# Patch embedding, WKV layer, attention and a top-2 mixture of eight experts

A Trainium2 kernel in raw Bass, and a series of changes to it. Each change is traced through the code, then its result is given.

Every engine but `sp` walks the same list of steps, `STEPS`, for a patch embedding, a WKV layer with its feed-forward, and an attention layer over pairs of images. The expert phase then gathers tokens in `MT` = 25 lists of 128, runs each list through one expert and scatter-adds the result into `out`. Each PSUM result is a job that `PLACE` assigns to one of eight banks in order. `full` waits on `bank_full` for a finished job, `freed` marks its evacuation, and `taken` or `begin` wait on `bank_free`. Many SBUF buffers are double, and named semaphores order the engines wherever no bank does.

## The inputs

The reference program's inputs, by name, type and shape:

~~~text
x: float32 [32, 3, 96, 96]
L0_tok_W: float32 [192, 768]
L0_tok_b: float32 [192]
L0_attn_ln1_w: float32 [192]
L0_attn_ln1_b: float32 [192]
L0_attn_ln2_w: float32 [192]
L0_attn_ln2_b: float32 [192]
L0_attn_decay: float32 [192]
L0_attn_first: float32 [192]
L0_attn_Wk_a: float32 [192, 192]
L0_attn_Wv_a: float32 [192, 192]
L0_attn_Wr_a: float32 [192, 192]
L0_attn_Wo_a: float32 [192, 192]
L0_attn_Wk_f: float32 [768, 192]
L0_attn_Wv_f: float32 [192, 768]
L0_attn_Wr_f: float32 [192, 192]
L0_ffn_norm1_w: float32 [192]
L0_ffn_norm1_b: float32 [192]
L0_ffn_qkv_w: float32 [576, 192]
L0_ffn_qkv_b: float32 [576]
L0_ffn_proj_w: float32 [192, 192]
L0_ffn_proj_b: float32 [192]
L0_ffn_norm2_w: float32 [192]
L0_ffn_norm2_b: float32 [192]
L0_ffn_w_gate: float32 [192, 8]
L0_ffn_W1: float32 [8, 192, 768]
L0_ffn_b1: float32 [8, 768]
L0_ffn_W2: float32 [8, 768, 192]
L0_ffn_b2: float32 [8, 192]
~~~

## The kernel

This version passes the check below. Parts that the changes do not touch are left out, as marked.

~~~python
from contextlib import ExitStack
import concourse.bass as bass
from concourse import mybir
F32 = mybir.dt.float32
I32 = mybir.dt.int32
U32 = mybir.dt.uint32
ALU = mybir.AluOpType
ACT = mybir.ActivationFunctionType
AX = mybir.AxisListType
B, NT, C = 32, 36, 192
TOK = B * NT
PD = 768
KP = PD // 128
G = 4
GI = B // G
GT = GI * NT
T = 96
GTILES = GT // T
TILES = TOK // T
C1 = C - 128
HID = 768
HB = HID // 128
NH, HD = 12, 16
HS = 3
NS = NH // HS
E = 8
MT = (2 * TOK + E * 127) // 128
EPS = 1e-5
FAR = -1e38
CI = 16
IC = CI + CI // 2
PITCH = NT + 1
WL = IC * PITCH + 1
WS = WL + 1
WN = IC * NT
CONST = [("ident", 128), ("iota", 128), ("before", T), ("ones", T), ("head0", 8), ("head1", 4),
         ("slab", C), ("slot", MT + 1), ("token", TILES), ("spare", 1), ("keep", E * TILES),
         ("tile", TILES), ("power", 6)]
CHAN = ["ln1_w", "ln1_b", "ln2_w", "ln2_b", "n1_w", "n1_b", "n2_w", "n2_b", "decay", "first",
        "q_b", "k_b", "v_b"]
def offsets(parts):
    at, out = 0, {}
    for name, n in parts:
        out[name] = (at, n)
        at += n
    return out, at
CAT, CN = offsets(CONST)
VAT = {name: 2 * i for i, name in enumerate(CHAN)}
def schedule():
    def front(g):
        return [("tok", g), ("stats", "a", g), ("apply", "a", g), ("turn", "a", g), ("kvr", g)]
    def ffn(g, h):
        return [[("wo", g), ("stats", "2", g)], [("wo", h), ("stats", "2", h)],
                [("apply", "2", g), ("turn", "2", g)], [("kf", g)],
                [("apply", "2", h), ("turn", "2", h)], [("rv", g)], [("kf", h)], [("stats", "b", g)],
                [("rv", h)], [("stats", "b", h)]]
    def keys(g):
        return [[("apply", "b", g)], [("turn", "b", g), ("qk", g)], [("spread", g)]]
    def attention(g):
        pairs = range(GI // 2 * g, GI // 2 * (g + 1))
        out = [[("score", pairs[0])]]
        for p in pairs[1:]:
            out.append([("score", p), ("value", p - 1)])
        out.append([("value", pairs[-1])])
        return out
    def back(g):
        return [[("proj", g), ("stats", "g", g)], [("apply", "g", g), ("turn", "g", g), ("logits", g)]]
    def weave(*lists):
        out, n = [], max(len(x) for x in lists)
        at = [0] * len(lists)
        for i in range(n):
            for k, x in enumerate(lists):
                while at[k] < (i + 1) * len(x) / n:
                    out += x[at[k]]
                    at[k] += 1
        return out
    def wkv(c):
        return [[("wkv", c, i)] for i in range(WKV_PARTS)]
# ... lines 79 to 87 left out
WKV_PARTS = 7
def jobs_of(step):
# ... lines 90 to 103 left out
    if kind == "qk":
        return [(n, x, b) for n in ("q", "k") for b in range(2)]
    if kind == "score":
        return [("s", x), ("v", x)]
    if kind == "value":
        return [("pt", x), ("pv", x), ("ot", x)]
    if kind == "proj":
        return [("proj", t) for t in tiles]
    if kind == "logits":
        return [("lg", x)]
    return []
def moe_jobs():
    out = [("rank",), ("gturn",), ("list",)] + [("b2", t) for t in range(TILES)]
    out += [("xt", 0), ("xt", 1), ("h", 0, 0), ("h", 0, 1)]
    for j in range(MT):
        out += [("ht", j, 0), ("ht", j, 1)]
        if j + 1 < MT:
            out += [("h", j + 1, 0), ("h", j + 1, 1)]
        if j + 2 < MT:
            out.append(("xt", j + 2))
        out.append(("y", j))
    return out
def build(nc, xp, chan, const, tokw, tokb, kvrw, wow, kfw, rfw, vfw, qkvw, projw, projb, gatew,
          w1a, w1b, w2, b2, out):
    STEPS = schedule()
    JOBS = [j for s in STEPS for j in jobs_of(s)] + moe_jobs()
    NBANK = 8
    PLACE = {j: (n % NBANK, n // NBANK) for n, j in enumerate(JOBS)}
    LNS = [s[1:] for s in STEPS if s[0] == "stats"]
    APPLIED = [s[1:] for s in STEPS if s[0] == "apply"]
    TURNED = [s[1:] for s in STEPS if s[0] == "turn"]
    assert LNS and len(set(JOBS)) == len(JOBS)
    ctx = ExitStack()
    with ctx:
        def sb(name, shape, dt=F32):
            return ctx.enter_context(nc.sbuf_tensor(name, shape, dt))
        def sem(name):
            return ctx.enter_context(nc.semaphore(name))
        ARENA = 2 * E * HID + E * HB * C
        arena = sb("arena", [128, ARENA])
        at = [0]
        def carve(n):
            at[0] += n
            assert at[0] <= ARENA
            return arena[:, at[0] - n:at[0]]
        K, KU, V, ER = ([carve(WS) for _ in range(2)] for _ in range(4))
        W, MF, MB, E1F, E1B, E2F, E2B, EVF, EVB = (carve(WS) for _ in range(9))
        P3 = carve(3 * WN)
        Z = [carve(WN) for _ in range(2)]
        TOKW = carve(KP * C)
# ... lines 154 to 157 left out
        XP = patch[:, :].rearrange("p (g k t) -> p g k t", g=G, k=KP)
        KE = [patch[:, i * GI * NH * NT:(i + 1) * GI * NH * NT] for i in range(2)]
        ffn = sb("ffn", [128, HB * GT + GTILES * C + 2 * HID])
        KF = ffn[:, 0:HB * GT].rearrange("p (m t) -> p m t", m=HB)
        TH = ffn[:, HB * GT:HB * GT + GTILES * C].rearrange("p (t c) -> p t c", t=GTILES)
        KFW = ffn[:, HB * GT + GTILES * C:].rearrange("p (b n) -> p b n", b=2)
        KVRW = sb("kvrw", [128, 2, 3 * C])
        WOW = sb("wow", [128, 2, C])
        RFW = sb("rfw", [128, 2, C])
        VFW = sb("vfw", [128, HB, C])
        QKVW = sb("qkvw", [128, 2, 3 * C])
        PROJW = sb("projw", [128, 2, C])
        HTB = KVRW[:, :, :].rearrange("p b n -> p (b n)").rearrange("p (r b t) -> p r b t", r=2, b=2)
        GATEW = sb("gatew", [128, 2, E])
        CH = sb("chans", [128, 2 * len(CHAN)])
        WU = sb("wu", [128, 4])
        CO = sb("consts", [128, CN])
        TOKB = sb("tokb_s", [T, C])
        PROJB = sb("projb_s", [T, C])
        B2 = sb("b2_s", [T, C])
        H = sb("h", [T, TILES, C])
        X = sb("x", [T, TILES, C])
        XH = sb("xh", [T, 2 * GTILES, C])
        HT = sb("ht", [128, 2, 2, GT])
        ST = sb("st", [T, TILES, 6])
        MV = sb("mv", [T, TILES, 2])
        VA = sb("va", [T, G, 2, GTILES])
        RS = sb("rs", [T, G, 2, GTILES])
        QT = sb("qt", [128, 2, 2, GT + 32])
        KT = sb("kt", [128, 2, 2, GT])
        HR = sb("hr", [128, 2, 2, 2 * HS * NT])
        VE = sb("ve", [108, 2, 2 * C])
        S = sb("s", [128, 2, NH * NT])
        MX = sb("mx", [128, 2, NH])
        SUM = sb("sum", [128, 2, NH])
        RI = sb("ri", [128, 2, NH])
        PT = sb("pt", [108, 2, 512])
        O = sb("o", [128, 2, C])
        OT = sb("ot", [128, 2, 2, GT])
        LG = sb("lg", [T, TILES, E])
        TOP = sb("top", [T, TILES, E])
        TIX = sb("tix", [T, TILES, E], U32)
        banks = ctx.enter_context(nc.psum_tensor("banks", [128, NBANK, 512], F32))
# ... lines 201 to 230 left out
        mask_ready = sem("mask_ready")
        gf_ready = sem("gf_ready")
        gm_ready = sem("gm_ready")
        table_ready = sem("table_ready")
        index_ready = sem("index_ready")
        base_stored = sem("base_stored")
        gathered = [sem(f"gathered{i}") for i in range(3)]
        scattered = sem("scattered")
        def full(eng, job):
            b, n = PLACE[job]
            eng.wait_ge(bank_full[b], n + 1)
            return banks[:, b, :]
        def freed(ins, job):
            ins.then_inc(bank_free[PLACE[job][0]], 1)
        def taken(eng, job):
            b, n = PLACE[job]
            eng.wait_ge(bank_free[b], n + 1)
        def const_(name, rows=128):
            a, n = CAT[name]
            return CO[0:rows, a:a + n]
        def chan_(name, b, lo=0, hi=None):
            a = VAT[name] + b
            return CH[lo:(128 if b == 0 else C1) if hi is None else hi, a:a + 1]
        def turned_(eng, kind, g):
            for b in range(2):
                taken(eng, ("turn", kind, g, b))
        class Chain:
            def __init__(self, eng, s):
                self.eng, self.s, self.n = eng, s, 0
            def then(self, ins):
                self.n += 1
                ins.then_inc(self.s, 1)
            def settle(self):
                self.eng.wait_ge(self.s, self.n)
            def step(self, ins):
                self.then(ins)
                self.settle()
        def bc(ap, shape):
            return ap.to_broadcast(shape)
        def here(x):
            return x[:, 1:1 + IC * PITCH].rearrange("p (i t) -> p i t", t=PITCH)[:, :, 0:NT]
        def before(x):
            return x[:, 0:IC * PITCH].rearrange("p (i t) -> p i t", t=PITCH)[:, :, 0:NT]
        def behind(x):
            return x[:, 2:2 + IC * PITCH].rearrange("p (i t) -> p i t", t=PITCH)[:, :, 0:NT]
        def dense(x):
            return x.rearrange("p (i t) -> p i t", t=NT)
        def group_tiles(g):
            return range(GTILES * g, GTILES * (g + 1))
        rat = [0]
        def rcarve(n):
            rat[0] += n
            assert rat[0] <= G * KP * GT
            return patch[0:T, rat[0] - n:rat[0]]
        NC2 = 2 * TILES
        ONEB = rcarve(NC2 * 128).rearrange("p (i b) -> p i b", b=128)
        RT = rcarve(NC2 * 2 * MT).rearrange("p (i a) -> p i a", a=2 * MT)
        GE = rcarve(NC2 * (MT + 1)).rearrange("p (i a) -> p i a", a=MT + 1)
        AA = rcarve(NC2 * MT).rearrange("p (i a) -> p i a", a=MT)
        GM = rcarve(TILES * T).rearrange("p (t k) -> p t k", t=TILES)
        qat = {"q": 0, "k": 0}
        def qcarve(n, where="q"):
            whole = (QT if where == "q" else KT)[:, :, :, :].rearrange("p a b t -> p (a b t)")
            qat[where] += n
            assert qat[where] <= whole.shape[1]
            return whole[:, qat[where] - n:qat[where]]
        M1, M2, M12, GF, TOTC, CUM, SF, TMP = (qcarve(TILES * E)[0:T] for _ in range(8))
        GFT = qcarve(T)[0:T]
        IXF, DD, GG, NE8, TE8, END, BASE, SL, AQ, BB = (qcarve(NC2)[0:T] for _ in range(10))
        CMP = qcarve(E * TILES)[0:T].rearrange("p (e t) -> p e t", e=E)
        EJC = qcarve(MT * E, "k")[0:T].rearrange("p (j e) -> p j e", e=E)
        EJ = qcarve(MT, "k")[0:T]
        assert MT <= 32 and 128 * 9 >= TOK
        fat = [0]
        def fcarve(n):
            fat[0] += n
            assert fat[0] <= ffn.shape[1]
            return ffn[:, fat[0] - n:fat[0]]
        XG = [qcarve(C, "k") for _ in range(3)]
        YG = [S[:, i, 0:C] for i in range(2)]
        XT = [fcarve(256).rearrange("p (b t) -> p b t", b=2) for _ in range(2)]
        LST = fcarve(2 * MT)
        LT2 = fcarve(2 * MT).rearrange("p (a j) -> p a j", a=2)
        IG, IS, EJI = (fcarve(MT).bitcast(I32) for _ in range(3))
        HSB = [fcarve(HID) for _ in range(2)]
        HST = [fcarve(HID) for _ in range(2)]
        xh_dram = nc.dram_tensor("xh_scratch", [TOK, C], F32).ap()
        block = ctx.enter_context(nc.Block())
        @block.sync
        def _(sp):
            def load(name, dst, src):
                sp.dma_start(dst, src).then_inc(loaded[name], 16)
            load("tokw", TOKW, tokw)
            for g in range(G):
                sp.dma_start(XP[:, g], xp[:, g]).then_inc(patch_loaded[g], 16)
                if g == 0:
                    load("tokb", TOKB[:, :], tokb)
                    load("const", CO[:, :], const)
                    load("chan", CH[:, :], chan)
                    load("kvrw", KVRW[:, :, :], kvrw)
            load("wow", WOW[:, :, :], wow)
            load("kfw", KFW, kfw)
            load("rfw", RFW[:, :, :], rfw)
            load("vfw", VFW[:, :, :], vfw)
            load("qkvw", QKVW[:, :, :], qkvw)
            load("projw", PROJW[:, :, :], projw)
            load("projb", PROJB[:, :], projb)
            load("gatew", GATEW[:, :, :], gatew)
            load("b2", B2[:, :], b2)
            full(sp, ("wo", TILES - 1))
            full(sp, ("wo", TILES - GTILES - 1))
            load("w1a", W1A, w1a)
            load("w1b", W1B[0:C1 + 1], w1b)
            load("w2", W2, w2)
            for n, (kind, g) in enumerate(APPLIED):
                if kind == "g":
                    sp.wait_ge(xh_ready, n + 1)
                    sp.dma_start(xh_dram[GT * g:GT * (g + 1), :].rearrange("(t p) c -> p t c", p=T),
                                 XH[:, GTILES * (g % 2):GTILES * (g % 2 + 1), :]).then_inc(xh_stored, 16)
            sp.wait_ge(gm_ready, 1)
            for t in range(TILES):
                taken(sp, ("b2", t))
            sp.dma_start(out[0:TOK, :].rearrange("(t p) c -> p t c", p=T), H[:, :, :]).then_inc(base_stored, 16)
            sp.dma_start(out[TOK:TOK + 128, :], O[:, 0, :]).then_inc(base_stored, 16)
            sp.wait_ge(base_stored, 32)
            sp.wait_ge(scattered, 16 * MT)
        @block.gpsimd
        def _(pool):
            ch = Chain(pool, pool_step)
            for x in (E1F, E1B, E2F, E2B, EVF, EVB):
                ch.then(pool.memset(x, 0.0))
# ... lines 362 to 366 left out
            pool.sem_inc(cleared, 1)
            pool.wait_ge(loaded["const"], 16)
            pool.wait_ge(loaded["projb"], 16)
            nstat = nxb = 0
            for step in STEPS:
                kind, g = step[0], step[-1]
                if kind == "stats":
                    n = 2 if step[1] in "ab" else 1
                    pool.wait_ge(var_ready, nstat + 1)
                    src = VA[:, g, 0:n, :].rearrange("p a t -> p (a t)")
                    dst = RS[:, g, 0:n, :].rearrange("p a t -> p (a t)")
                    pool.tensor_tensor(dst, src, const_("power", T)[:, 0:n * GTILES], ALU.pow).then_inc(rstd_ready, 1)
                    nstat += 1
                if kind == "stats" and step[1] == "2":
                    for t in group_tiles(g):
                        taken(pool, ("wo", t))
                    sl = slice(GTILES * g, GTILES * (g + 1))
                    pool.tensor_tensor(H[:, sl, :], H[:, sl, :], X[:, sl, :], ALU.add).then_inc(hx_ready, 1)
                if kind == "apply" and step[1] == "b":
                    pool.wait_ge(xb_ready, nxb + 1)
                    nxb += 1
                    sl = slice(GTILES * g, GTILES * (g + 1))
                    pool.tensor_tensor(X[:, sl, :], X[:, sl, :], bc(PROJB[:, :].unsqueeze(1), [T, GTILES, C]),
                                       ALU.add).then_inc(xpb_ready, 1)
                if kind == "score":
                    gg, q = divmod(g, GI // 2)
                    turned_(pool, "b", gg)
                    if g >= 2:
                        full(pool, ("v", g - 2))
                    for b in range(2):
                        rows = 128 if b == 0 else C1
                        src = HTB[0:rows, gg % 2, b, 2 * NT * q:2 * NT * (q + 1)].rearrange("p (a t) -> p a t", a=2)
                        dst = HR[0:rows, g % 2, b, :].rearrange("p (a s t) -> p a s t", a=2, s=HS)
                        pool.tensor_copy(dst, bc(src.unsqueeze(2), [rows, 2, HS, NT])).then_inc(hr_ready, 1)
                if kind == "stats" and step[1] == "g":
                    for t in group_tiles(g):
                        taken(pool, ("proj", t))
                    sl = slice(GTILES * g, GTILES * (g + 1))
                    pool.tensor_tensor(H[:, sl, :], H[:, sl, :], X[:, sl, :], ALU.add).then_inc(base_ready, 1)
            pool.wait_ge(index_ready, 1)
            pool.wait_ge(xh_stored, 16 * G)
            def gather(j):
                if j >= 3:
                    full(pool, ("xt", j - 3))
                pool.indirect_dma_start(XG[j % 3], None, xh_dram[:, :],
                                        bass.IndirectOffsetOnAxis(ap=IG[:, j:j + 1], axis=0)).then_inc(gathered[j % 3], 16)
            def scatter(j):
                taken(pool, ("y", j))
                if j == 0:
                    pool.wait_ge(base_stored, 32)
                else:
                    pool.wait_ge(scattered, 16 * j)
                pool.indirect_dma_start(out[:, :], bass.IndirectOffsetOnAxis(ap=IS[:, j:j + 1], axis=0),
                                        YG[j % 2], None, compute_op=ALU.add).then_inc(scattered, 16)
            for j in range(3):
                gather(j)
            for j in range(MT):
                if j + 3 < MT:
                    gather(j + 3)
                scatter(j)
            pool.wait_ge(scattered, 16 * MT)
        @block.scalar
        def _(act):
            ch = Chain(act, act_step)
            A = act.activation
            act.wait_ge(loaded["chan"], 16)
            act.wait_ge(cleared, 1)
            nexp = 0
            affine = {"a": ("ln1_w", "ln1_b"), "2": ("ln2_w", "ln2_b"), "b": ("n1_w", "n1_b"), "g": ("n2_w", "n2_b")}
            for step in STEPS:
# ... lines 437 to 448 left out
                if kind == "kvr":
                    c, half = divmod(g, 2)
                    if g == 0:
                        act.wait_ge(wu_ready, 1)
                    for w in range(3):
                        for b in range(2):
# ... lines 455 to 458 left out
                            src = ps[lo:hi, 0:GT].rearrange("p (i t) -> p i t", t=NT)
                            def dst(x):
                                return here(x)[lo:hi, cols, :]
                            if w == 0:
# ... lines 463 to 469 left out
                if kind == "wkv" and step[2] in EXPS:
                    for what in EXPS[step[2]]:
                        act.wait_ge(diff_ready, nexp + 1)
                        nexp += 1
                        if what == "p":
# ... lines 475 to 492 left out
                if kind == "rv":
                    if ffs(STEPS, g):
                        act.wait_ge(h_ready, ffs(STEPS, g)[1])
                    for i, t in enumerate(group_tiles(g)):
                        ps = full(act, ("rv", t))
                        A(TH[0:T, i, :], ps[0:T, 0:C], ACT.Tanh, scale=0.5).then_inc(th_ready, 1)
                if kind == "qk":
                    for n, dst in (("q", QT), ("k", KT)):
                        if n == "q" and g >= 2:
                            full(act, ("s", (g - 1) * GI // 2 - 1))
                        if n == "k" and g >= 2:
                            act.wait_ge(ke_ready, g - 1)
                        for b in range(2):
                            rows = 128 if b == 0 else C1
                            job = (n, g, b)
                            ps = full(act, job)
                            ins = A(dst[0:rows, g % 2, b, 0:GT], ps[0:rows, 0:GT], ACT.Identity, bias=chan_(n + "_b", b))
                            freed(ins, job)
                if kind == "score":
                    p = step[1]
                    taken(act, ("s", p))
                    A(S[:, p % 2, :], S[:, p % 2, :], ACT.Exp, scale=HD ** -0.5).then_inc(p_ready, 1)
                if kind == "value":
                    p = step[1]
                    job = ("pt", p)
                    ps = full(act, job)
                    if p >= 2:
                        full(act, ("pv", p - 2))
                    freed(A(PT[:, p % 2, :], ps[0:108, :], ACT.Copy), job)
                    job = ("ot", p)
# ... lines 523 to 526 left out
                    for b in range(2):
# ... lines 528 to 531 left out
                        if b == 1:
                            freed(ins, job)
            act.wait_ge(top_ready, 1)
            A(DD[:, 0:TILES], DD[:, 0:TILES], ACT.Exp).then_inc(e2_ready, 1)
            act.wait_ge(gm_ready, 1)
            def turned(j):
                job = ("xt", j)
                ps = full(act, job)
                if j >= 2:
                    full(act, ("h", j - 2, 1))
                A(XT[j % 2][:, 0, :], ps[:, 0:128], ACT.Identity, bias=chan_("n2_b", 0), scale=chan_("n2_w", 0))
                freed(A(XT[j % 2][0:C1, 1, :], ps[0:C1, 128:256], ACT.Identity, bias=chan_("n2_b", 1), scale=chan_("n2_w", 1)), job)
            def gelu(j):
                if j >= 2:
                    full(act, ("ht", j - 2, 1))
                for i in range(2):
                    job = ("h", j, i)
                    ps = full(act, job)
                    freed(A(HSB[j % 2][:, 384 * i:384 * (i + 1)], ps[:, 0:384], ACT.Gelu), job)
            turned(0)
            turned(1)
            gelu(0)
            for j in range(1, MT):
                gelu(j)
                if j + 1 < MT:
                    turned(j + 1)
        @block.vector
        def _(dve):
            ch = Chain(dve, dve_step)
            TTR, TS, STT, CP, RED = dve.tensor_tensor, dve.tensor_scalar, dve.scalar_tensor_tensor, dve.tensor_copy, dve.tensor_reduce
            dve.wait_ge(loaded["chan"], 16)
            dve.wait_ge(loaded["const"], 16)
            dve.wait_ge(cleared, 1)
            ch.step(TS(WU[:, 0:4], CH[:, VAT["decay"]:VAT["decay"] + 4], 1.0 / NT, None, ALU.mult))
# ... lines 566 to 568 left out
            dve.sem_inc(wu_ready, 1)
            dve.wait_ge(loaded["tokb"], 16)
            def tok(g):
                for t in group_tiles(g):
                    ps = full(dve, ("tok", t))
                    freed(TTR(H[:, t, :], ps[0:T, 0:C], TOKB[:, :], ALU.add), ("tok", t))
                for t in group_tiles(g):
                    taken(dve, ("tok", t))
# ... lines 577 to 619 left out
            def ready(ins):
                ins.then_inc(diff_ready, 1)
            def exped(n):
                dve.wait_ge(exp_ready, n)
# ... lines 624 to 674 left out
            def wo(g):
                for t in group_tiles(g):
                    ps = full(dve, ("wo", t))
                    freed(TTR(X[:, t, :], ps[0:T, 0:C], X[:, t, :], ALU.add), ("wo", t))
                for t in group_tiles(g):
                    taken(dve, ("wo", t))
# ... lines 681 to 694 left out
            def spread(g):
# ... lines 696 to 699 left out
                for b, heads in ((0, 8), (1, 4)):
# ... lines 701 to 705 left out
                    for h in range(heads):
                        ins = TS(ke[:, :, h, :], src, const_(f"head{b}", rows)[:, h:h + 1], None, ALU.mult)
                        if (b, h) == (1, 3):
                            ins.then_inc(ke_ready, 1)
            def score(p):
                ps = full(dve, ("s", p))[:, 0:NH * NT].rearrange("p (h k) -> p h k", h=NH)
                e = S[:, p % 2, :].rearrange("p (h k) -> p h k", h=NH)
                ch.step(RED(MX[:, p % 2, :], ps, AX.X, ALU.max))
                if p >= 2:
                    full(dve, ("pt", p - 2))
                    full(dve, ("pv", p - 2))
                freed(TTR(e, ps, bc(MX[:, p % 2, :].unsqueeze(2), [128, NH, NT]), ALU.subtract), ("s", p))
                pv = full(dve, ("v", p))[0:108, 0:2 * C].rearrange("p (a c) -> p a c", a=2)
                freed(TTR(VE[:, p % 2, :].rearrange("p (a c) -> p a c", a=2), pv,
                          bc(const_("slab", 108).unsqueeze(1), [108, 2, C]), ALU.mult), ("v", p))
            def value(p):
                e = S[:, p % 2, :].rearrange("p (h k) -> p h k", h=NH)
                dve.wait_ge(p_ready, p + 1)
# ... lines 724 to 733 left out
            def proj(g):
                nproj[0] += 1
                dve.wait_ge(xpb_ready, projs(STEPS, g))
                for t in group_tiles(g):
                    ps = full(dve, ("proj", t))
                    freed(TTR(X[:, t, :], ps[0:T, 0:C], X[:, t, :], ALU.add), ("proj", t))
                for t in group_tiles(g):
                    taken(dve, ("proj", t))
            def logits(g):
                ps = full(dve, ("lg", g))[0:T, 0:GTILES * E].rearrange("p (t e) -> p t e", e=E)
                freed(CP(LG[:, GTILES * g:GTILES * (g + 1), :], ps), ("lg", g))
                taken(dve, ("lg", g))
                for t in group_tiles(g):
                    ch.then(dve.max(TOP[:, t, :], LG[:, t, :]))
                ch.settle()
                for t in group_tiles(g):
                    ch.then(dve.max_index(TIX[:, t, :], TOP[:, t, :], LG[:, t, :]))
                ch.settle()
# ... lines 752 to 775 left out
            def te(x):
                return x.rearrange("p (t e) -> p t e", e=E)
# ... lines 778 to 818 left out
            ch.step(RED(AQ, GE[:, :, 1:MT + 1], AX.X, ALU.add))
            ch.step(STT(BB, AQ, -128.0, SL, ALU.mult, ALU.add))
            token = const_("token", T)
            for c in range(2):
                sl = slice(TILES * c, TILES * (c + 1))
                ch.then(TTR(RT[:, sl, 0:MT], AA[:, sl, :], bc(token.unsqueeze(2), [T, TILES, MT]), ALU.mult))
                ch.then(TTR(RT[:, sl, MT:2 * MT], AA[:, sl, :], bc(g12[:, c, :].unsqueeze(2), [T, TILES, MT]), ALU.mult))
            for i in range(NC2):
                ch.then(TS(ONEB[:, i, :], iota, BB[:, i:i + 1], None, ALU.is_equal))
            ch.settle()
            dve.sem_inc(table_ready, 1)
            ch.step(TTR(EJC[:, :, :], bc(iota[:, 0:MT].unsqueeze(2), [T, MT, E]), bc(END[:, 0:E].unsqueeze(1), [T, MT, E]), ALU.is_ge))
            ch.step(RED(EJ[:, :], EJC[:, :, :], AX.X, ALU.add))
            ch.step(TS(EJI[0:T, :], EJ[:, :], float(E - 1), None, ALU.min))
            ps = full(dve, ("list",))
            freed(CP(LST[:, :], ps[:, 0:2 * MT]), ("list",))
            taken(dve, ("list",))
            ch.then(TS(LT2[:, 0, :], LST[:, 0:MT], -1.0, 0.0, ALU.add, ALU.max))
            ch.then(TS(LT2[:, 1, :], LST[:, 0:MT], 0.0, const_("spare"), ALU.is_equal, ALU.mult))
            ch.settle()
            ch.then(CP(IG[:, :], LT2[:, 0, :]))
            ch.then(STT(IS[:, :], LST[:, 0:MT], -1.0, LT2[:, 1, :], ALU.add, ALU.add))
            ch.settle()
            dve.sem_inc(index_ready, 1)
            ps = full(dve, ("gturn",))
            freed(CP(GFT[:, :], ps[0:T, 0:T]), ("gturn",))
            taken(dve, ("gturn",))
            for t in range(TILES):
                ch.then(TS(GM[:, t, :], GFT[:, :], const_("tile", T)[:, t:t + 1], None, ALU.mult))
            ch.then(dve.memset(O[:, 0, :], 0.0))
            for j in range(2):
                ch.then(dve.memset(XT[j][C1:C1 + 1, 1, :], 1.0))
            ch.settle()
            dve.sem_inc(gm_ready, 1)
            dve.wait_ge(base_ready, G)
            for t in range(TILES):
                ps = full(dve, ("b2", t))
                freed(TTR(H[:, t, :], ps[0:T, 0:C], H[:, t, :], ALU.add), ("b2", t))
            def hst(j):
                if j >= 2:
                    full(dve, ("y", j - 2))
                for i in range(2):
                    job = ("ht", j, i)
                    ps = full(dve, job)
                    freed(CP(HST[j % 2][:, 384 * i:384 * (i + 1)], ps[:, 0:384]), job)
            for j in range(MT):
                hst(j)
                if j >= 2:
                    dve.wait_ge(scattered, 16 * (j - 1))
                ps = full(dve, ("y", j))
                freed(TS(YG[j % 2], ps[:, 0:C], LST[:, MT + j:MT + j + 1], None, ALU.mult), ("y", j))
        @block.tensor
        def _(pe):
            ident = const_("ident")
            mm = pe.matmul
            def begin(job):
                b, n = PLACE[job]
                if n:
                    pe.wait_ge(bank_free[b], n)
                return banks[:, b, :]
            def end(ins, job):
                ins.then_inc(bank_full[PLACE[job][0]], 1)
            for n in ("tokw", "const"):
                pe.wait_ge(loaded[n], 16)
            tw = TOKW.rearrange("p (k c) -> p k c", k=KP)
            def over_channels(dst, wt, act_, cols, base=0, moving=None):
                mm(dst, act_[0], wt[0], start=True, stop=False)
                return mm(dst, act_[1], wt[1], start=False, stop=True)
            def w_(wt, lo, hi, base=0):
                return wt[:, 0, lo:hi], wt[base:base + C1, 1, lo:hi]
            def h_(g, lo, hi, ht=HT):
                return ht[:, g % 2, 0, lo:hi], ht[0:C1, g % 2, 1, lo:hi]
            seen = set()
            def need(*ns):
                for n in ns:
                    if n not in seen:
                        pe.wait_ge(loaded[n], 16)
                        seen.add(n)
            nqk = [0]
            for step in STEPS:
# ... lines 899 to 940 left out
                elif kind == "rv":
                    nth = ffs(STEPS, g)[1] if ffs(STEPS, g) else 0
                    for i, t in enumerate(group_tiles(g)):
                        ps = begin(("rv", t))
                        over_channels(ps[0:T, 0:C], w_(RFW, 0, C), h_(g, T * i, T * (i + 1)), None)
                        if i == 0:
                            pe.wait_ge(kf_ready, HB * (nth + 1))
                        for m in range(HB):
                            ins = mm(ps[0:T, C:2 * C], KF[:, m, T * i:T * (i + 1)], VFW[:, m, :], start=(m == 0), stop=(m == HB - 1))
# ... lines 950 to 959 left out
                elif kind == "score":
                    p = g
                    gg, q = divmod(p, GI // 2)
                    pe.wait_ge(ke_ready, gg + 1)
                    for b in range(2):
                        taken(pe, ("q", gg, b))
# ... lines 966 to 973 left out
                    ps = begin(("v", p))
                    pe.wait_ge(hr_ready, 2 * (p + 1))
                    for a in range(2):
                        h01 = (HR[:, p % 2, 0, 108 * a:108 * (a + 1)], HR[0:C1, p % 2, 1, 108 * a:108 * (a + 1)])
# ... lines 978 to 1009 left out
                elif kind == "logits":
# ... lines 1011 to 1013 left out
                    for i in range(GTILES):
                        ins = over_channels(ps[0:T, E * i:E * (i + 1)], w_(GATEW, 0, E), h_(g, T * i, T * (i + 1)), None)
                    end(ins, ("lg", g))
            pe.wait_ge(mask_ready, 1)
            ps = begin(("rank",))
            mm(ps[0:T, 0:T], const_("before", T), M12[:, :], start=True, stop=True)
            end(mm(ps[0:T, T:2 * T], const_("ones", T), M12[:, :], start=True, stop=True), ("rank",))
            pe.wait_ge(gf_ready, 1)
            ps = begin(("gturn",))
            end(pe.transpose(ps[0:T, 0:T], GF[:, :], ident[0:T, 0:T]), ("gturn",))
            pe.wait_ge(table_ready, 1)
            ps = begin(("list",))
            for i in range(NC2):
                ins = mm(ps[:, 0:2 * MT], ONEB[:, i, :], RT[:, i, :], start=(i == 0), stop=(i == NC2 - 1))
            end(ins, ("list",))
            pe.wait_ge(gm_ready, 1)
            need("b2")
            for t in range(TILES):
                ps = begin(("b2", t))
                end(mm(ps[0:T, 0:C], GM[:, t, :], B2[:, :], start=True, stop=True), ("b2", t))
            need("w1a", "w1b", "w2")
            def turn_tokens(j):
                pe.wait_ge(gathered[j % 3], 16 * (j // 3 + 1))
                ps = begin(("xt", j))
                pe.transpose(ps[:, 0:128], XG[j % 3][:, 0:128], ident)
                end(pe.transpose(ps[0:C1, 128:256], XG[j % 3][:, 128:C], ident), ("xt", j))
            def up(j):
                e = expert[j] = pe.value_load(EJI[0:1, j:j + 1], min_val=0, max_val=E - 1)
                taken(pe, ("xt", j))
                for i in range(2):
                    ps = begin(("h", j, i))
                    mm(ps[:, 0:384], XT[j % 2][:, 0, :], W1A[:, bass.ds(e, 1), 384 * i:384 * (i + 1)], start=True, stop=False)
                    end(mm(ps[:, 0:384], XT[j % 2][0:C1 + 1, 1, :], W1B[0:C1 + 1, bass.ds(e, 1), 384 * i:384 * (i + 1)],
                           start=False, stop=True), ("h", j, i))
            def turn_hidden(j):
                for i in range(2):
                    taken(pe, ("h", j, i))
                    ps = begin(("ht", j, i))
                    for k in range(3):
                        at_ = 384 * i + 128 * k
                        ins = pe.transpose(ps[:, 128 * k:128 * (k + 1)], HSB[j % 2][:, at_:at_ + 128], ident)
                    end(ins, ("ht", j, i))
            def down(j):
                ps = begin(("y", j))
                for k in range(HB):
                    if k % 3 == 0:
                        taken(pe, ("ht", j, k // 3))
                    ins = mm(ps[:, 0:C], HST[j % 2][:, 128 * k:128 * (k + 1)], W2[:, bass.ds(expert[j], 1), C * k:C * (k + 1)],
                             start=(k == 0), stop=(k == HB - 1))
                end(ins, ("y", j))
            expert = {}
            turn_tokens(0)
            turn_tokens(1)
            up(0)
            for j in range(MT):
                turn_hidden(j)
                if j + 1 < MT:
                    up(j + 1)
                if j + 2 < MT:
                    turn_tokens(j + 2)
                down(j)
EXPS = {1: ("e1f", "e2f", "e1b", "e2b"), 2: ("p",)}
def ffs(steps, g):
    order = [s[-1] for s in steps if s[0] == "rv"]
    n = order.index(g)
    return (order[n - 1], n) if n else None
def projs(steps, g):
    return [s[-1] for s in steps if s[0] == "apply" and s[1] == "b"].index(g) + 1
def ht_readers(steps, step):
    n, kind, g = steps.index(step), step[1], step[2]
    if kind == "b":
        return [("v", (g - 1) * GI // 2 - 1)] if g >= 2 else [("kvr", G - 1, 2, 1)]
    for s in reversed(steps[:n]):
        if s[0] in ("kvr", "rv", "logits") and s[-1] % 2 == g % 2:
            return [jobs_of(s)[-1]]
    return []
def kernel(**inputs):
# ... lines 1091 to 1094 left out
    def blocks(w):
        return np.stack([w[0:128], np.concatenate([w[128:192], w[128:192]])], 1)
    def rows(v, n):
        return np.broadcast_to(v, (n, len(v)))
    qb = a["L0_ffn_qkv_b"]
# ... lines 1100 to 1114 left out
    arrays = {
# ... lines 1116 to 1123 left out
        "b2": np.tile(a["L0_ffn_b2"], (TILES, 1)),
# ... lines 1125 to 1127 left out
    for name, v in arrays.items():
        data["in_" + name] = np.ascontiguousarray(v)
        args[name] = nc.dram_tensor("in_" + name, v.shape, F32, kind="ExternalInput").ap()
    args["out"] = nc.dram_tensor("out_0", (TOK + 128, C), F32, kind="ExternalOutput").ap()
# ... lines 1132 to 1135 left out
~~~

## The check

Each version is built for the chip and then run in the instruction-level simulator with its race detector on. The run must end, and the outputs must be finite and agree with the reference within bounds. A version can fail by a data race (a PSUM bank conflict among them), a semaphore race, a deadlock, NaN or inf, wrong values, a read of memory that it has not written, or a refusal by the build. The simulator fills memory that was never written with NaN and refuses most reads of bytes that still belong to an earlier tile.

## Change 1, to the kernel above

This one passes the check and is taken as given; some later changes start from it.

~~~diff
--- before.py
+++ after.py
@@ -58,9 +58,9 @@
         return [[("apply", "b", g)], [("turn", "b", g), ("qk", g)], [("spread", g)]]
     def attention(g):
         pairs = range(GI // 2 * g, GI // 2 * (g + 1))
-        out = [[("score", pairs[0])]]
+        out = [[("triple", pairs[0])], [("score", pairs[0])]]
         for p in pairs[1:]:
-            out.append([("score", p), ("value", p - 1)])
+            out.append([("triple", p), ("score", p), ("value", p - 1)])
         out.append([("value", pairs[-1])])
         return out
     def back(g):
@@ -113,7 +113,7 @@
         return [("lg", x)]
     return []
 def moe_jobs():
-    out = [("rank",), ("gturn",), ("list",)] + [("b2", t) for t in range(TILES)]
+    out = [("rank",), ("gturn",), ("list",)] + [("b2", t) for t in range(0, TILES, 2)]
     out += [("xt", 0), ("xt", 1), ("h", 0, 0), ("h", 0, 1)]
     for j in range(MT):
         out += [("ht", j, 0), ("ht", j, 1)]
@@ -348,7 +348,7 @@
                     sp.dma_start(xh_dram[GT * g:GT * (g + 1), :].rearrange("(t p) c -> p t c", p=T),
                                  XH[:, GTILES * (g % 2):GTILES * (g % 2 + 1), :]).then_inc(xh_stored, 16)
             sp.wait_ge(gm_ready, 1)
-            for t in range(TILES):
+            for t in range(0, TILES, 2):
                 taken(sp, ("b2", t))
             sp.dma_start(out[0:TOK, :].rearrange("(t p) c -> p t c", p=T), H[:, :, :]).then_inc(base_stored, 16)
             sp.dma_start(out[TOK:TOK + 128, :], O[:, 0, :]).then_inc(base_stored, 16)
@@ -824,12 +824,22 @@
                 ch.then(TTR(RT[:, sl, 0:MT], AA[:, sl, :], bc(token.unsqueeze(2), [T, TILES, MT]), ALU.mult))
                 ch.then(TTR(RT[:, sl, MT:2 * MT], AA[:, sl, :], bc(g12[:, c, :].unsqueeze(2), [T, TILES, MT]), ALU.mult))
             for i in range(NC2):
-                ch.then(TS(ONEB[:, i, :], iota, BB[:, i:i + 1], None, ALU.is_equal))
-            ch.settle()
-            dve.sem_inc(table_ready, 1)
+                if i == 0:
+                    ch.settle()
+                TS(ONEB[:, i, :], iota, BB[:, i:i + 1], None, ALU.is_equal).then_inc(table_ready, 1)
             ch.step(TTR(EJC[:, :, :], bc(iota[:, 0:MT].unsqueeze(2), [T, MT, E]), bc(END[:, 0:E].unsqueeze(1), [T, MT, E]), ALU.is_ge))
             ch.step(RED(EJ[:, :], EJC[:, :, :], AX.X, ALU.add))
             ch.step(TS(EJI[0:T, :], EJ[:, :], float(E - 1), None, ALU.min))
+            ps = full(dve, ("gturn",))
+            freed(CP(GFT[:, :], ps[0:T, 0:T]), ("gturn",))
+            taken(dve, ("gturn",))
+            for t in range(TILES):
+                ch.then(TS(GM[:, t, :], GFT[:, :], const_("tile", T)[:, t:t + 1], None, ALU.mult))
+            ch.then(dve.memset(O[:, 0, :], 0.0))
+            for j in range(2):
+                ch.then(dve.memset(XT[j][C1:C1 + 1, 1, :], 1.0))
+            ch.settle()
+            dve.sem_inc(gm_ready, 1)
             ps = full(dve, ("list",))
             freed(CP(LST[:, :], ps[:, 0:2 * MT]), ("list",))
             taken(dve, ("list",))
@@ -840,20 +850,10 @@
             ch.then(STT(IS[:, :], LST[:, 0:MT], -1.0, LT2[:, 1, :], ALU.add, ALU.add))
             ch.settle()
             dve.sem_inc(index_ready, 1)
-            ps = full(dve, ("gturn",))
-            freed(CP(GFT[:, :], ps[0:T, 0:T]), ("gturn",))
-            taken(dve, ("gturn",))
-            for t in range(TILES):
-                ch.then(TS(GM[:, t, :], GFT[:, :], const_("tile", T)[:, t:t + 1], None, ALU.mult))
-            ch.then(dve.memset(O[:, 0, :], 0.0))
-            for j in range(2):
-                ch.then(dve.memset(XT[j][C1:C1 + 1, 1, :], 1.0))
-            ch.settle()
-            dve.sem_inc(gm_ready, 1)
             dve.wait_ge(base_ready, G)
-            for t in range(TILES):
-                ps = full(dve, ("b2", t))
-                freed(TTR(H[:, t, :], ps[0:T, 0:C], H[:, t, :], ALU.add), ("b2", t))
+            for t in range(0, TILES, 2):
+                ps = full(dve, ("b2", t))[0:T, 0:2 * C].rearrange("p (t c) -> p t c", t=2)
+                freed(TTR(H[:, t:t + 2, :], ps, H[:, t:t + 2, :], ALU.add), ("b2", t))
             def hst(j):
                 if j >= 2:
                     full(dve, ("y", j - 2))
@@ -1021,16 +1021,17 @@
             pe.wait_ge(gf_ready, 1)
             ps = begin(("gturn",))
             end(pe.transpose(ps[0:T, 0:T], GF[:, :], ident[0:T, 0:T]), ("gturn",))
-            pe.wait_ge(table_ready, 1)
             ps = begin(("list",))
             for i in range(NC2):
+                pe.wait_ge(table_ready, i + 1)
                 ins = mm(ps[:, 0:2 * MT], ONEB[:, i, :], RT[:, i, :], start=(i == 0), stop=(i == NC2 - 1))
             end(ins, ("list",))
             pe.wait_ge(gm_ready, 1)
             need("b2")
-            for t in range(TILES):
+            for t in range(0, TILES, 2):
                 ps = begin(("b2", t))
-                end(mm(ps[0:T, 0:C], GM[:, t, :], B2[:, :], start=True, stop=True), ("b2", t))
+                mm(ps[0:T, 0:C], GM[:, t, :], B2[:, :], start=True, stop=True)
+                end(mm(ps[0:T, C:2 * C], GM[:, t + 1, :], B2[:, :], start=True, stop=True), ("b2", t))
             need("w1a", "w1b", "w2")
             def turn_tokens(j):
                 pe.wait_ge(gathered[j % 3], 16 * (j // 3 + 1))
~~~

## Change 2, to the kernel above

~~~diff
--- before.py
+++ after.py
@@ -234,7 +234,7 @@
         table_ready = sem("table_ready")
         index_ready = sem("index_ready")
         base_stored = sem("base_stored")
-        gathered = [sem(f"gathered{i}") for i in range(3)]
+        gathered = sem("gathered")
         scattered = sem("scattered")
         def full(eng, job):
             b, n = PLACE[job]
@@ -409,7 +409,7 @@
                 if j >= 3:
                     full(pool, ("xt", j - 3))
                 pool.indirect_dma_start(XG[j % 3], None, xh_dram[:, :],
-                                        bass.IndirectOffsetOnAxis(ap=IG[:, j:j + 1], axis=0)).then_inc(gathered[j % 3], 16)
+                                        bass.IndirectOffsetOnAxis(ap=IG[:, j:j + 1], axis=0)).then_inc(gathered, 16)
             def scatter(j):
                 taken(pool, ("y", j))
                 if j == 0:
@@ -1033,7 +1033,7 @@
                 end(mm(ps[0:T, 0:C], GM[:, t, :], B2[:, :], start=True, stop=True), ("b2", t))
             need("w1a", "w1b", "w2")
             def turn_tokens(j):
-                pe.wait_ge(gathered[j % 3], 16 * (j // 3 + 1))
+                pe.wait_ge(gathered, 16 * (j + 1))
                 ps = begin(("xt", j))
                 pe.transpose(ps[:, 0:128], XG[j % 3][:, 0:128], ident)
                 end(pe.transpose(ps[0:C1, 128:256], XG[j % 3][:, 128:C], ident), ("xt", j))
~~~

The change replaces the three `gathered` semaphores, one per `XG` buffer, with a single semaphore that every gather increments and `turn_tokens` awaits at `16 * (j + 1)`. Two things are to be checked: whether that count implies that gather `j` itself has fully landed while later gathers are in flight, and whether each `XG` buffer is refilled only after the transposes of job `("xt", j - 3)` have read it.

`pool` issues `gather(0)`, `gather(1)` and `gather(2)` in `for j in range(3)`. Only `j >= 3` meets `full(pool, ("xt", j - 3))`, so the three are in flight together, and each adds 16 to the one `gathered`. The Trainium skill's DMA page says that sixteen engines each post +1 when their own share has landed, and that two transfers sharing a semaphore can fill each other's count.

`turn_tokens(0)` waits for `16 * (0 + 1)` = 16 while up to 48 can arrive. Ten increments of gather 0 and six of gathers 1 and 2 make 16. `pe.transpose` then reads `XG[0]` while six shares of gather 0 are still outstanding. The wait does not name gather 0, and on a chip stale rows could be read.

Refilling is ordered: `gather(j)` waits for `("xt", j - 3)`, whose increment sits on the second transpose, and matmuls complete in program order. That protects the old contents only. The first `gathered` wait is a semaphore race.

Verdict: it fails with a semaphore race.

Result: the version failed with a semaphore race.

~~~text
SemaphoreRace: PE (I-3779) waits for semaphore $167 gathered >= 16, which can be met by Pool (I-270) (incremented it to 16) and also by Pool (I-276) (incremented it to 48): on hardware the wait may pass after either.
~~~

## Change 3, on top of change 1

~~~diff
--- before.py
+++ after.py
@@ -388,16 +388,6 @@
                     sl = slice(GTILES * g, GTILES * (g + 1))
                     pool.tensor_tensor(X[:, sl, :], X[:, sl, :], bc(PROJB[:, :].unsqueeze(1), [T, GTILES, C]),
                                        ALU.add).then_inc(xpb_ready, 1)
-                if kind == "score":
-                    gg, q = divmod(g, GI // 2)
-                    turned_(pool, "b", gg)
-                    if g >= 2:
-                        full(pool, ("v", g - 2))
-                    for b in range(2):
-                        rows = 128 if b == 0 else C1
-                        src = HTB[0:rows, gg % 2, b, 2 * NT * q:2 * NT * (q + 1)].rearrange("p (a t) -> p a t", a=2)
-                        dst = HR[0:rows, g % 2, b, :].rearrange("p (a s t) -> p a s t", a=2, s=HS)
-                        pool.tensor_copy(dst, bc(src.unsqueeze(2), [rows, 2, HS, NT])).then_inc(hr_ready, 1)
                 if kind == "stats" and step[1] == "g":
                     for t in group_tiles(g):
                         taken(pool, ("proj", t))
~~~

The change removes from the `pool` engine's step loop the `score` branch that copies `HTB` into `HR` and increments `hr_ready`. Two things are to be checked: whether some remaining instruction raises `hr_ready` to the `2 * (p + 1)` that `pe` awaits, and whether `HR[:, p % 2]` holds the repeated `HTB` columns of pair `p` when the `("v", p)` matmuls read it.

In the version it starts from, the removed branch issues two `pool.tensor_copy` per pair, one for each `b`, each with `.then_inc(hr_ready, 1)`. After pair p that makes 2 * (p + 1), exactly the count in `pe.wait_ge(hr_ready, 2 * (p + 1))`. Sixteen pairs gave 32 increments, and all of them leave with the branch. The `("triple", p)` entries of `attention(g)` name a step; the copies were keyed on `kind == "score"`.

At pair 0 `pe` runs `begin(("v", 0))` and then waits for `hr_ready` to reach 2 with the count at 0. The `("v", 0)` matmuls stand behind that wait. `dve`, in `score(0)`, evacuates `("s", 0)` and parks at `full(dve, ("v", 0))`. `pool` walks past the score step with nothing to issue there, and every later job of `pe` is queued behind the wait, so the engines stop for good.

`HR[:, 0]` also loses its copies, so the matmuls would read columns never filled. `pe` parks before that read, and the deadlock is met first.

Verdict: it deadlocks.

Result: the version deadlocked.

~~~text
DeadlockException: Deadlock detected!
simulate(): machine quiescent with 30 timeline(s) still parked — deadlock:
  core 0 I-151: parked on SemWait { wait: SyncWait { sync_type: semaphore, id: 142, ant_name: Some("var_ready"), wait_mode: sem_ge_imm, wait_value: Some(11), wait_reg: None }, receive_overhead_ns: 35 }
  core 0 I-153: parked on DeviceAcquire { device: Engine { engine: Pool, component: WAIT_STAGE }, role: OTHER, parts: DeviceParts { mask: 65535, mode: 0 } }
  core 0 I-1555: parked on SemWait { wait: SyncWait { sync_type: semaphore, id: 124, ant_name: Some("bank_full3"), wait_mode: sem_ge_imm, wait_value: Some(12), wait_reg: None }, receive_overhead_ns: 7 }
  core 0 I-1557: parked on DeviceAcquire { device: Engine { engine: DVE, component: WAIT_STAGE }, role: OTHER, parts: DeviceParts { mask: 65535, mode: 0 } }
[cut]
~~~

## Change 4, on top of change 1

~~~diff
--- before.py
+++ after.py
@@ -388,16 +388,6 @@
                     sl = slice(GTILES * g, GTILES * (g + 1))
                     pool.tensor_tensor(X[:, sl, :], X[:, sl, :], bc(PROJB[:, :].unsqueeze(1), [T, GTILES, C]),
                                        ALU.add).then_inc(xpb_ready, 1)
-                if kind == "score":
-                    gg, q = divmod(g, GI // 2)
-                    turned_(pool, "b", gg)
-                    if g >= 2:
-                        full(pool, ("v", g - 2))
-                    for b in range(2):
-                        rows = 128 if b == 0 else C1
-                        src = HTB[0:rows, gg % 2, b, 2 * NT * q:2 * NT * (q + 1)].rearrange("p (a t) -> p a t", a=2)
-                        dst = HR[0:rows, g % 2, b, :].rearrange("p (a s t) -> p a s t", a=2, s=HS)
-                        pool.tensor_copy(dst, bc(src.unsqueeze(2), [rows, 2, HS, NT])).then_inc(hr_ready, 1)
                 if kind == "stats" and step[1] == "g":
                     for t in group_tiles(g):
                         taken(pool, ("proj", t))
@@ -508,6 +498,17 @@
                             ps = full(act, job)
                             ins = A(dst[0:rows, g % 2, b, 0:GT], ps[0:rows, 0:GT], ACT.Identity, bias=chan_(n + "_b", b))
                             freed(ins, job)
+                if kind == "triple":
+                    p = step[1]
+                    gg, q = divmod(p, GI // 2)
+                    turned_(act, "b", gg)
+                    if p >= 2:
+                        full(act, ("v", p - 2))
+                    for b in range(2):
+                        rows = 128 if b == 0 else C1
+                        src = HTB[0:rows, gg % 2, b, 2 * NT * q:2 * NT * (q + 1)].rearrange("p (a t) -> p a t", a=2)
+                        dst = HR[0:rows, p % 2, b, :].rearrange("p (a s t) -> p a s t", a=2, s=HS)
+                        A(dst, bc(src.unsqueeze(2), [rows, 2, HS, NT]), ACT.Copy).then_inc(hr_ready, 1)
                 if kind == "score":
                     p = step[1]
                     taken(act, ("s", p))
~~~

The change moves the copies that fill `HR` from the `score` branch of `pool` to a `triple` branch of `act`, written as broadcast `ACT.Copy` activations. Two things are to be checked: whether the waits `act` meets at each `triple` step can be satisfied by work not queued behind it, and whether `HTB` is complete and `HR[:, p % 2]` no longer read when each copy runs.

At `("triple", p)` `act` meets two waits. `turned_(act, "b", gg)` needs both evacuations of the group's turn jobs, and `keys(g)` lists that turn step ahead of `qk` and `spread`, on which the group's scores depend. `full(act, ("v", p - 2))` needs `pe` to finish pair p - 2. What that job needs through `hr_ready` is `2 * (p - 1)`, supplied by triples 0 to p - 2, which stand earlier on `act`'s own queue. Neither wait asks for work queued behind the triple.

The copies read `HTB` only after `turned_` has seen both halves, b = 0 and 1, evacuated. They write `HR[:, p % 2]`, last read by the `("v", p - 2)` matmuls, and that job is full before the write. Each triple adds two to `hr_ready`, and the `pool` branch that used to add them is deleted, so the count after pair p is 2 * (p + 1), as `pe` awaits. ScalarE's queue is strict FIFO, so that count covers both halves of pair p. Source and destination views match those of the deleted copies, with `HS` = 3 repeats.

Verdict: it passes the check.

Result: the version passed the check.

## Change 5, to the kernel above

~~~diff
--- before.py
+++ after.py
@@ -508,6 +508,17 @@
                             ps = full(act, job)
                             ins = A(dst[0:rows, g % 2, b, 0:GT], ps[0:rows, 0:GT], ACT.Identity, bias=chan_(n + "_b", b))
                             freed(ins, job)
+                if kind == "triple":
+                    p = step[1]
+                    gg, q = divmod(p, GI // 2)
+                    turned_(act, "b", gg)
+                    if p >= 2:
+                        full(act, ("v", p - 2))
+                    for b in range(2):
+                        rows = 128 if b == 0 else C1
+                        src = HTB[0:rows, gg % 2, b, 2 * NT * q:2 * NT * (q + 1)].rearrange("p (a t) -> p a t", a=2)
+                        dst = HR[0:rows, p % 2, b, :].rearrange("p (a s t) -> p a s t", a=2, s=HS)
+                        A(dst, bc(src.unsqueeze(2), [rows, 2, HS, NT]), ACT.Copy).then_inc(hr_ready, 1)
                 if kind == "score":
                     p = step[1]
                     taken(act, ("s", p))
@@ -543,7 +554,7 @@
                 freed(A(XT[j % 2][0:C1, 1, :], ps[0:C1, 128:256], ACT.Identity, bias=chan_("n2_b", 1), scale=chan_("n2_w", 1)), job)
             def gelu(j):
                 if j >= 2:
-                    full(act, ("ht", j - 2, 1))
+                    full(act, ("y", j - 2))
                 for i in range(2):
                     job = ("h", j, i)
                     ps = full(act, job)
~~~

The change adds a `triple` branch to `act` that fills `HR`, and makes `gelu(j)` wait for `("y", j - 2)` instead of `("ht", j - 2, 1)`. Two things are to be checked: whether `("y", j - 2)` can complete without `gelu(j)` and implies that `HSB[j % 2]` has been read, and whether `HR` and `hr_ready` keep exactly one producer per pair under `STEPS`.

On `pe`, trip j - 2 runs `turn_hidden(j - 2)`, `up(j - 1)`, `turn_tokens(j)`, `down(j - 2)`. From `act` these need `gelu(j - 2)` and `turned(j - 1)`, both ahead of `gelu(j)` on its queue. A trip has six jobs over eight banks: in steady state `("y", j - 2)` reuses the bank of `("h", j - 2, 1)` and `("xt", j)` that of `("h", j - 2, 0)`, both freed by `gelu(j - 2)`. The `h` jobs of j - 1 reuse the `ht` banks of j - 3, freed by `dve`. So `down(j - 2)` finishes without `gelu(j)`. It follows the transposes of `HSB[j % 2]` on `pe`, and the Trainium skill's TensorE page has matmuls complete in program order, so a full `("y", j - 2)` means that buffer has been read.

`attention(g)` emits the pair steps as `("score", p)` and `("value", p)`, and `pool`'s `score` branch still makes two copies per pair. The new branch is keyed on `"triple"`, which `attention(g)` does not emit, so `hr_ready` reaches 2 * (p + 1) from `pool` alone and `HR` has one writer.

Verdict: it passes the check.

Result: the version passed the check.

## Change 6, on top of change 5

~~~diff
--- before.py
+++ after.py
@@ -554,7 +554,7 @@
                 freed(A(XT[j % 2][0:C1, 1, :], ps[0:C1, 128:256], ACT.Identity, bias=chan_("n2_b", 1), scale=chan_("n2_w", 1)), job)
             def gelu(j):
                 if j >= 2:
-                    full(act, ("y", j - 2))
+                    full(act, ("ht", j - 2, 1))
                 for i in range(2):
                     job = ("h", j, i)
                     ps = full(act, job)
~~~

The change makes `gelu(j)` wait for `("ht", j - 2, 1)` instead of `("y", j - 2)` before it writes `HSB[j % 2]`. Two things are to be checked: whether `("ht", j - 2, 1)` being full implies that every transpose in `turn_hidden(j - 2)` has read that `HSB` buffer, and whether the reads of `HST` in `down(j - 2)` stay protected by other waits.

`turn_hidden(j - 2)` issues six transposes of `HSB[j % 2]`, three for each half i. `end(ins, ("ht", j, i))` puts the increment on the third transpose of a half. A transpose is a matmul, and matmuls complete in program order, so `("ht", j - 2, 1)` being full means all six have read the buffer, the half i = 0 included. `gelu(j)` then overwrites `HSB[j % 2]` safely. The wait needs `turned(j - 2)` and `gelu(j - 2)`, both earlier on `act`, and `dve`'s release of older banks, so it can be met before `gelu(j)` runs.

`down(j - 2)` reads `HST[j % 2]`, a separate `fcarve` from `HSB`, and `gelu` does not write it. Its writer is `hst(j)` on `dve`, which begins with `full(dve, ("y", j - 2))` for j >= 2. That increment sits on the last of the `HB` = 6 matmuls of `down(j - 2)`, so every read is over before `CP` writes the buffer again. In the other direction, `down(j)` calls `taken(pe, ("ht", j, k // 3))` at k = 0 and 3, so each half is copied before it is read.

Verdict: it passes the check.

Result: the version passed the check.
